# Softmax row totals of the last half-batch rerouted through the row-sum path, with the first batch's group-mean slot moved

A Trainium2 kernel in raw Bass, reviewed for correctness before it was run.

## The reference

~~~python
import numpy as np
import jax
import jax.numpy as jnp
def _softmax(x, axis=-1):
    return jax.nn.softmax(x, axis=axis)
def _gelu(x):
    return jax.nn.gelu(x, approximate=True)
def _silu(x):
    return jax.nn.silu(x)
def _sigmoid(x):
    return jax.nn.sigmoid(x)
def _layernorm(x, axis=-1, eps=1e-5):
    m = jnp.mean(x, axis=axis, keepdims=True)
    v = jnp.var(x, axis=axis, keepdims=True)
    return (x - m) / jnp.sqrt(v + eps)
def _scatter_add(tgt, idx, src, axis=0):
    return tgt.at[idx].add(src)
def _segment_sum(src, seg, n):
    return jax.ops.segment_sum(src, seg, n)
kernel_name = 'mk_conv_seq_d1_conv_nchw256_8f67ee'
def setup_inputs(seed: int = 0):
    np.random.seed(seed)
    _w = jnp.asarray
    def _rec_inputs():
        import jax
        import jax.numpy as jnp
        _gk = jax.random.key(seed)
        x = 7.22e-05 + 1 * jax.random.normal(jax.random.fold_in(_gk, 1), (32, 256, 32, 32), jnp.float32)
        return x
    x = _rec_inputs()
    def _L0_conv_setup():
        import jax, jax.numpy as jnp
        import numpy as np
        GROUPS = 8
        EPS = 1e-05
        def _group_norm(x, w, b):
            B, C, H, W = x.shape
            xr = x.reshape(B, GROUPS, C // GROUPS, H, W)
            mean = xr.mean(axis=(2, 3, 4), keepdims=True)
            var = xr.var(axis=(2, 3, 4), keepdims=True)
            h = (xr - mean) * jax.lax.rsqrt(var + EPS)
            h = h.reshape(B, C, H, W)
            return h * w[None, :, None, None] + b[None, :, None, None]
        key = jax.random.key(seed)
        ks = jax.random.split(key, 4)
        B, C, H, W = (32, 256, 32, 32)
        x = jax.random.normal(ks[0], (B, C, H, W), dtype=jnp.float32)
        norm_w = jnp.ones((C,), dtype=jnp.float32)
        norm_b = jnp.zeros((C,), dtype=jnp.float32)
        qkv_w = jax.random.normal(ks[1], (3 * C, C), dtype=jnp.float32) * (1.0 / np.sqrt(C))
        qkv_b = jnp.zeros((3 * C,), dtype=jnp.float32)
        proj_w = jax.random.normal(ks[2], (C, C), dtype=jnp.float32) * (1.0 / np.sqrt(C))
        proj_b = jnp.zeros((C,), dtype=jnp.float32)
        return {'x': x, 'norm_w': norm_w, 'norm_b': norm_b, 'qkv_w': qkv_w, 'qkv_b': qkv_b, 'proj_w': proj_w, 'proj_b': proj_b}
    _L0_conv_all = _L0_conv_setup()
    _L0_conv_in = {k: v for k, v in _L0_conv_all.items() if k in ('norm_w', 'norm_b', 'qkv_w', 'qkv_b', 'proj_w', 'proj_b', )}
    del _L0_conv_all
    return {
        "x": x,
        "L0_conv_norm_w": _L0_conv_in["norm_w"],
        "L0_conv_norm_b": _L0_conv_in["norm_b"],
        "L0_conv_qkv_w": _L0_conv_in["qkv_w"],
        "L0_conv_qkv_b": _L0_conv_in["qkv_b"],
        "L0_conv_proj_w": _L0_conv_in["proj_w"],
        "L0_conv_proj_b": _L0_conv_in["proj_b"],
    }
def reference(x, L0_conv_norm_w, L0_conv_norm_b, L0_conv_qkv_w, L0_conv_qkv_b, L0_conv_proj_w, L0_conv_proj_b):
    import jax
    import jax.numpy as jnp
    def _L0_conv_ref(x, norm_w, norm_b, qkv_w, qkv_b, proj_w, proj_b):
        import jax, jax.numpy as jnp
        import numpy as np
        GROUPS = 8
        EPS = 1e-05
        def _group_norm(x, w, b):
            B, C, H, W = x.shape
            xr = x.reshape(B, GROUPS, C // GROUPS, H, W)
            mean = xr.mean(axis=(2, 3, 4), keepdims=True)
            var = xr.var(axis=(2, 3, 4), keepdims=True)
            h = (xr - mean) * jax.lax.rsqrt(var + EPS)
            h = h.reshape(B, C, H, W)
            return h * w[None, :, None, None] + b[None, :, None, None]
        B, C, H, W = x.shape
        h = _group_norm(x, norm_w, norm_b)
        qkv = jnp.einsum('bchw,oc->bohw', h, qkv_w) + qkv_b[None, :, None, None]
        q, k, v = jnp.split(qkv, 3, axis=1)
        N = H * W
        q = q.reshape(B, C, N).transpose(0, 2, 1)
        k = k.reshape(B, C, N)
        v = v.reshape(B, C, N).transpose(0, 2, 1)
        scale = C ** (-0.5)
        attn = jax.nn.softmax(jnp.einsum('bqc,bck->bqk', q, k) * scale, axis=-1)
        h = jnp.einsum('bqk,bkc->bqc', attn, v)
        h = h.transpose(0, 2, 1).reshape(B, C, H, W)
        h = jnp.einsum('bchw,oc->bohw', h, proj_w) + proj_b[None, :, None, None]
        return x + h
    def _gn(v, G=32, eps=1e-5):
        B_, C_, H_, W_ = v.shape
        g = v.reshape(B_, G, C_ // G, H_, W_)
        m = jnp.mean(g, axis=(2, 3, 4), keepdims=True)
        s = jnp.var(g, axis=(2, 3, 4), keepdims=True)
        return ((g - m) / jnp.sqrt(s + eps)).reshape(v.shape)
    def _ln_c(v, eps=1e-6):
        m = jnp.mean(v, axis=1, keepdims=True)
        s = jnp.var(v, axis=1, keepdims=True)
        return (v - m) / jnp.sqrt(s + eps)
    def _ln_t(v, eps=1e-5):
        m = jnp.mean(v, axis=-1, keepdims=True)
        s = jnp.var(v, axis=-1, keepdims=True)
        return (v - m) / jnp.sqrt(s + eps)
    def _to_tokens(v):
        B_, C_, H_, W_ = v.shape
        return v.reshape(B_, C_, H_ * W_).transpose(0, 2, 1)
    def _from_tokens(t, like):
        B_, C_, H_, W_ = like.shape
        return t.transpose(0, 2, 1).reshape(B_, C_, H_, W_)
    x = _L0_conv_ref(x, L0_conv_norm_w, L0_conv_norm_b, L0_conv_qkv_w, L0_conv_qkv_b, L0_conv_proj_w, L0_conv_proj_b)
    return x
_drawn_inputs = setup_inputs
def setup_inputs(seed=0):
    import zlib
    import numpy as np
    out = dict(_drawn_inputs(seed))
    spreads = {'L0_conv_norm_w': (1.0, 0.2),
     'L0_conv_norm_b': (0.0, 0.1),
     'L0_conv_qkv_b': (0.0, 0.1),
     'L0_conv_proj_b': (0.0, 0.1)}
    factors = {}
    for name, (base, spread) in spreads.items():
        noise = np.random.default_rng([zlib.crc32(name.encode()), seed]).standard_normal(out[name].shape)
        drawn = base * np.exp(spread * noise) if base else spread * noise
        out[name] = jnp.asarray(drawn.astype(out[name].dtype))
    for name, factor in factors.items():
        out[name] = (out[name] * factor).astype(out[name].dtype)
    return out
~~~

## The kernel before

This version passed the check below.

Parts that the change does not touch are left out, as marked.

~~~python
from contextlib import ExitStack
import concourse.bass as bass
from concourse import mybir
def attention_program(nc, x, norm_w, norm_w_cols, norm_b, qkv_w, qkv_b_cols, proj_w_t, proj_b_cols, out):
    f32, f16 = mybir.dt.float32, mybir.dt.float16
    ALU = mybir.AluOpType
    ACT = mybir.ActivationFunctionType
    AX = mybir.AxisListType
    P = 128
    B, C, HH, WW = x.shape
    N = HH * WW
    CK = C // P
    QT = N // P
    HALF_SLOTS = 2
    HALF = N // 2
    GROUP = C // 8
    EPS = 1e-5
    SCALE = float(C) ** -0.5
    TOP = 4.0
    VEC = 4096.0
    LN_P = 6.931471805599453
    VW = C + 1
    KPIECES = 2 * CK
    PIECES = KPIECES + QT
    GQ = N // HALF_SLOTS
    GT = GQ // P
    BLOCKS = 4
    PAIRS = QT // 2
    BANKS = 4
    XRING = 4
    VALUES_BEFORE = {0: 0, 2: 3, 4: 5, 6: 7}
    VALUES_BEHIND = {0: 1, 1: 2, 3: 4, 5: 6}
    KEYS_BEFORE = {4: 1, 6: 3}
    KEYS_BEHIND = {3: 0, 5: 2}
    EXP, HIGH = 0, 1
    ACT_AT = {3: ((EXP, 0), (HIGH, 0), (EXP, 1)), 4: ((HIGH, 1),), 5: ((EXP, 2), (HIGH, 2)),
              6: ((EXP, 3),), 7: ((HIGH, 3),)}
    LOW_AT = {4: 0, 5: 1, 6: 2, 7: 3}
    NORM_AT = {"statistics 0": (0, 0), "statistics 1": (0, 2), "means": (0, 4), "deviations": (0, 5),
               "squares": (0, 6), "variance": (0, 7), "normalise": (1, 0), "high 0": (1, 0), "high 1": (1, 1)}
    FIRST_NORM_AT = {"statistics 0": (0, 0), "statistics 1": (0, 1), "means": (0, 2), "deviations": (0, 3),
                     "squares": (0, 4), "variance": (0, 4), "normalise": (0, 5), "high 0": (0, 6), "high 1": (0, 7)}
    ROWSUM_HIGH, ROWSUM_LOW, TOTAL, INVERT, CHUNK0, CHUNK1 = 1, 2, 3, 4, 5, 1
    x_v = x.rearrange("b (c p) h w -> b p c (h w)", p=P)
    out_v = out.rearrange("b (c p) h w -> b p c (h w)", p=P)
    ctx = ExitStack()
    with ctx:
        def sb(name, shape, dt):
            return ctx.enter_context(nc.sbuf_tensor(name, shape, dt))
        def sem(name):
            return ctx.enter_context(nc.semaphore(name))
        ximg = sb("ximg", [P, XRING, CK, N], f32)
        norm32 = sb("norm32", [P, CK, N], f32)
        n_hi = sb("n_hi", [P, 2, CK, N], f16)
        n_lo = sb("n_lo", [P, 2, CK, N], f16)
        t_hi = sb("t_hi", [P, 2, CK, N], f16)
        t_lo = sb("t_lo", [P, 2, CK, N], f16)
        v_hi = sb("v_hi", [P, 2, QT, C], f16)
        v_lo = sb("v_lo", [P, 2, QT, C], f16)
        score = [sb(f"score{h}", [P, QT, GQ], f32) for h in range(2)]
        p_hi = [sb(f"p_hi{h}", [P, QT, GQ], f16) for h in range(2)]
        p_lo = [sb(f"p_lo{h}", [P, QT, GQ], f16) for h in range(2)]
        runmax = [sb(f"runmax{h}", [P, GQ], f32) for h in range(2)]
        maxcol = sb("maxcol", [P, GT], f32)
        maxrow = sb("maxrow", [P, GQ], f32)
        pairsum = sb("pairsum", [P, 2, GQ], f32)
        rowsum = sb("rowsum", [P, GQ], f32)
        rowsum_hi = sb("rowsum_hi", [P, GQ], f16)
        rowsum_lo = sb("rowsum_lo", [P, GQ], f16)
        inverse = sb("inverse", [P, GQ], f32)
        scaled = sb("scaled", [P, CK, GQ], f32)
# ... lines 72 to 96 left out
        ones = sb("ones", [P, P], f32)
        ones16 = sb("ones16", [P, P], f16)
        gmean = sb("gmean", [P, P], f32)
        mhalf = sb("mhalf", [P, CK], f32)
# ... lines 101 to 106 left out
        rstd = sb("rstd", [P, CK], f32)
        ckey = sb("ckey", [P, QT], f32)
        ln_p = sb("ln_p", [P, 1], f32)
        ps_s = [ctx.enter_context(nc.psum_tensor(f"ps_s{i}", [P, GQ], f32)) for i in range(BANKS)]
        ps_o = [ctx.enter_context(nc.psum_tensor(f"ps_o{i}", [P, 512], f32)) for i in range(2)]
        ps_m = ctx.enter_context(nc.psum_tensor("ps_m", [P, 512], f32))
        ps_x = ctx.enter_context(nc.psum_tensor("ps_x", [P, 512], f32))
# ... lines 114 to 159 left out
        phi_ready = sem("phi_ready")
        plo_ready = sem("plo_ready")
        added = sem("added")
        rowsum_ready = sem("rowsum_ready")
        rshi_ready = sem("rshi_ready")
        rslo_ready = sem("rslo_ready")
        total_done = sem("total_done")
        inverse_ready = sem("inverse_ready")
        values_done = sem("values_done")
        scaled_ready = sem("scaled_ready")
        res_ready = sem("res_ready")
        block = ctx.enter_context(nc.Block())
        def count(b, j):
            return b * QT + (j + 1)
        def tile_count(b, h, k):
            return b * (2 * QT) + (h * QT + k + 1)
        def pair_count(b, h, p):
            return b * (2 * PAIRS) + (h * PAIRS + p + 1)
        def group_count(b, h):
            return b * 2 + (h + 1)
        def chunk_count(b, h, c):
            return b * (2 * CK) + (h * CK + c + 1)
        def added_count(b, h, p):
            return b * (2 * (PAIRS - 1)) + (h * (PAIRS - 1) + max(p, 1))
        def before_slot(b, h):
            return (b, 0) if h else (b - 1, 1)
        def piece_count(b, i):
            return b * PIECES + (i + 1)
        class Place:
            def __init__(self, par, ring):
                self.par, self.ring = par, ring
        def places(b, par, eng=None):
            def ring(d):
                if isinstance(b, int):
                    return (b + d) % XRING
                return eng.snap((b + (XRING + d)) & (XRING - 1)) if eng is not None else None
            return {d: Place((par + d) % 2, ring(d)) for d in (-2, -1, 0, 1)}
        def all_batches(eng, batch):
            batch(0, 0, False)
            batch(1, 1, False)
            with eng.Fori(1, B // 2 - 1) as pair:
                for par in range(2):
                    batch(pair * 2 + par, par, False)
            batch(B - 2, 0, False)
            batch(B - 1, 1, True)
        def pieces_at(b, h, k, last, values_at, keys_at):
            if h == 0 and k in values_at:
                return [(0, b, KPIECES + values_at[k])]
            if h == 1 and k in keys_at and not last:
                return [(1, b + 1, keys_at[k])]
            return []
        def pieces_before(b, h, k, last):
            return pieces_at(b, h, k, last, VALUES_BEFORE, KEYS_BEFORE)
        def pieces_behind(b, h, k, last):
            return pieces_at(b, h, k, last, VALUES_BEHIND, KEYS_BEHIND)
        def piece_bank(b, i):
            if is_batch(b, 0):
                return (ps_o[0], ps_o[1], ps_m, ps_x)[i] if i < KPIECES else (ps_o[0], ps_o[1], ps_x)[(i - KPIECES) % 3]
            if is_batch(b, 1) and i < KPIECES:
                return (ps_o[0], ps_o[1], ps_x)[i % 3]
            return ps_x
        def norm_stage(name, b, h, k, last):
            return not last and (FIRST_NORM_AT if is_batch(b, 0) else NORM_AT)[name] == (h, k)
        def is_batch(b, n):
            return isinstance(b, int) and b == n
        @block.sync
        def _(sp):
# ... lines 227 to 262 left out
        def _(pool):
# ... lines 264 to 276 left out
            def take_maximum(b, h, p):
# ... lines 278 to 280 left out
                nc.gpsimd.tensor_tensor(two, two, maxrow[:, :].unsqueeze(1).broadcast_to([P, 2, GQ]),
                                        ALU.subtract).then_inc(shifted, 1)
            def add_pairs(b, h):
                for p in range(1, PAIRS):
                    pool.wait_ge(prob_ready, pair_count(b, h, p))
                    if p > 1:
                        pool.wait_ge(added, added_count(b, h, p - 1))
                    first = score[h][:, 0:2, :] if p == 1 else pairsum[:, :, :]
                    nc.gpsimd.tensor_tensor(pairsum[:, :, :], first, score[h][:, 2 * p:2 * p + 2, :],
                                            ALU.add).then_inc(added, 1)
            def fold_sum(b, h):
                pool.wait_ge(added, added_count(b, h, PAIRS - 1))
                nc.gpsimd.tensor_tensor(rowsum[:, :], pairsum[:, 0, :], pairsum[:, 1, :],
                                        ALU.add).then_inc(rowsum_ready, 1)
            def batch(b, par, last):
                w = places(b, par)
                first = is_batch(b, 0)
                if not first:
                    for p in range(PAIRS):
                        take_maximum(b - 1, 1, p)
                    add_pairs(b - 1, 1)
                if not last:
                    inverse_deviation(b + 1)
                if not first:
                    fold_sum(b - 1, 1)
                if not last:
                    split_low(w[1], b + 1, 0)
                    if first:
                        split_low(w[1], b + 1, 1)
                take_maximum(b, 0, 0)
                take_maximum(b, 0, 1)
                if not last and not first:
                    split_low(w[1], b + 1, 1)
                take_maximum(b, 0, 2)
                take_maximum(b, 0, 3)
                add_pairs(b, 0)
                fold_sum(b, 0)
            inverse_deviation(0)
            pool.wait_ge(amax_ready, 1)
            nc.gpsimd.partition_all_reduce(top[:, :], amax[:, 0:2], P, bass.bass_isa.ReduceOp.max).then_inc(top_ready, 1)
            all_batches(pool, batch)
            for p in range(0, PAIRS, 2):
                take_maximum(B - 1, 1, p)
        @block.scalar
        def _(act):
            def split_high(w, b, h):
                act.wait_ge(n32_ready, h + 1 if is_batch(b, 0) else (b + 1) * CK)
                at = slice(h * HALF, (h + 1) * HALF)
                nc.scalar.activation(n_hi[:, w.par, :, at], norm32[:, :, at], ACT.Copy).then_inc(nhi_ready, 1)
            def piece(w, b, i):
                act.wait_ge(piece_done, piece_count(b, i))
                bank = piece_bank(b, i)
                if i < KPIECES:
                    m, h = i % CK, i // CK
                    nc.scalar.activation(t_hi[:, w.par, m, h * HALF:(h + 1) * HALF], bank[:, :],
                                         ACT.Identity, bias=vecs[:, m:m + 1]).then_inc(piece_hi, 1)
                else:
                    nc.scalar.activation(v_hi[:, w.par, i - KPIECES, 0:C], bank[:, 0:C],
                                         ACT.Copy).then_inc(piece_hi, 1)
            def copy_scores(b, h, k):
                act.wait_ge(scores_done, tile_count(b, h, k))
                if h == 0:
                    act.wait_ge(c_ready, count(b, k))
                nc.scalar.activation(score[h][:, k, :], ps_s[k % BANKS][:, :], ACT.Identity,
                                     bias=ckey[:, k:k + 1]).then_inc(copied, 1)
            def copy_maximum(b, h):
                act.wait_ge(maxb_done, group_count(b, h))
                nc.scalar.activation(maxrow[:, :], ps_m[:, :], ACT.Copy).then_inc(maxrow_ready, 1)
            def rowsum_high(b, h):
                act.wait_ge(rowsum_ready, group_count(b, h))
                nc.scalar.activation(rowsum_hi[:, :], rowsum[:, :], ACT.Copy).then_inc(rshi_ready, 1)
            def exponent(b, h, p):
                two = slice(2 * p, 2 * p + 2)
                if is_batch(b, B - 1) and h == 1 and p % 2:
                    act.wait_ge(last_shifted, p // 2 + 1)
                elif is_batch(b, B - 1) and h == 1:
                    act.wait_ge(shifted, pair_count(b, h, p // 2))
                else:
                    act.wait_ge(shifted, pair_count(b, h, p))
                nc.scalar.activation(score[h][:, two, :], score[h][:, two, :], ACT.Exp, bias=ln_p[:, :],
                                     scale=unscale[:, 0:1]).then_inc(prob_ready, 1)
            def probability_high(b, h, p):
                two = slice(2 * p, 2 * p + 2)
                act.wait_ge(prob_ready, pair_count(b, h, p))
                nc.scalar.activation(p_hi[h][:, two, :], score[h][:, two, :], ACT.Copy).then_inc(phi_ready, 1)
            def batch(b, par, last):
                first = is_batch(b, 0)
                w = places(b, par)
                for h in range(2):
                    before = (b, 0) if h else (b - 1, 1)
                    softmax = not (first and h == 0)
                    for k in range(QT):
                        if k == 0 and not first:
                            act.wait_ge(plo_ready, pair_count(b - 1, h, PAIRS - 1))
                        if k in (0, 4, 6) and not first:
                            act.wait_ge(added, added_count(b - 1, h, k // 2))
# ... lines 377 to 381 left out
                        for half in range(2):
                            if norm_stage(f"high {half}", b, h, k, last):
                                split_high(w[1], b + 1, half)
                        if k == 1 and softmax:
                            copy_maximum(*before)
                        if k == ROWSUM_HIGH and not first:
                            rowsum_high(b - 1, h)
                        if softmax:
                            for kind, pair in ACT_AT.get(k, ()):
                                (exponent, probability_high)[kind](*before, pair)
            act.wait_ge(w2_done, 1)
            act.wait_ge(small_loaded, 5 * 16)
            for k in range(CK):
                nc.scalar.activation(w32[:, k, :], ps_s[1][:, k * C:(k + 1) * C], ACT.Copy,
                                     scale=nw_cols[:, k:k + 1]).then_inc(w32_ready, 1)
            w0 = places(0, 0)
            split_high(w0[0], 0, 0)
            act.wait_ge(scale_ready, 1)
            nc.scalar.activation(m_hi[:, :, :], m32[:, :, :], ACT.Copy, scale=factor[:, 0:1]).then_inc(whi_ready, 1)
            split_high(w0[0], 0, 1)
            nc.scalar.activation(w2_hi[:, :, 0:C], w32[:, :, :], ACT.Copy, scale=factor[:, 1:2]).then_inc(whi_ready, 1)
            act.wait_ge(w_ready, 1)
            for i in range(KPIECES):
                piece(w0[0], 0, i)
            all_batches(act, batch)
            rowsum_high(B - 1, 0)
            copy_maximum(B - 1, 1)
            for p in range(PAIRS):
                exponent(B - 1, 1, p)
                probability_high(B - 1, 1, p)
        @block.vector
        def _(dve):
            steps = [0]
            def step(ins):
                steps[0] += 1
                ins.then_inc(dstep, 1)
            def settle():
                dve.wait_ge(dstep, steps[0])
            V = nc.vector
            def channel_stats(w, b, c):
                if c == 0:
                    dve.wait_ge(x_loaded, (b + 1) * 16)
                for h in range(2):
                    V.bn_stats(stats[:, c, h, :], ximg[:, w.ring, c, h * HALF:(h + 1) * HALF])
                V.drain()
                V.bn_aggr(chan[:, c, :], stats[:, c, :, :].rearrange("p h s -> p (h s)")).then_inc(chan_ready, 1)
            def deviations(b):
                dve.wait_ge(gmean_done, b + 1)
                V.tensor_copy(grp[:, :, :].rearrange("p c s -> p (c s)"), ps_m[:, 0:2 * CK]).then_inc(grp_ready, 1)
                dve.wait_ge(grp_ready, b + 1)
                V.tensor_tensor(dev[:, :], chan[:, :, 0], grp[:, :, 0], ALU.subtract).then_inc(devstep, 1)
                dve.wait_ge(devstep, b + 1)
                V.tensor_tensor(dev2[:, :], dev[:, :], dev[:, :], ALU.mult).then_inc(dev_ready, 1)
            def variance(b):
                dve.wait_ge(gvar_done, b + 1)
                V.scalar_tensor_tensor(out=var[:, :], in0=ps_m[:, 0:CK], scalar=EPS, in1=grp[:, :, 1],
                                       op0=ALU.add, op1=ALU.add).then_inc(var_ready, 1)
            def normalise(w, b):
                dve.wait_ge(rstd_ready, b + 1)
                for c in range(CK):
                    V.tensor_scalar(norm32[:, c, :], ximg[:, w.ring, c, :], grp[:, c, 0:1],
# ... lines 443 to 456 left out
            def maximum(b, h, k):
                dve.wait_ge(copied, tile_count(b, h, k))
                if k == 0:
                    V.tensor_scalar(runmax[h][:, :], ps_s[0][:, :], ckey[:, 0:1], None, ALU.add).then_inc(maxed, 1)
                else:
                    dve.wait_ge(maxed, tile_count(b, h, k - 1))
                    V.scalar_tensor_tensor(out=runmax[h][:, :], in0=ps_s[k % BANKS][:, :], scalar=ckey[:, k:k + 1],
                                           in1=runmax[h][:, :], op0=ALU.add, op1=ALU.max).then_inc(maxed, 1)
            def reduce_maxima(b, h):
# ... lines 466 to 468 left out
            def prob_low(b, h, p):
                two = slice(2 * p, 2 * p + 2)
                dve.wait_ge(phi_ready, pair_count(b, h, p))
                V.tensor_tensor(p_lo[h][:, two, :], score[h][:, two, :], p_hi[h][:, two, :],
                                ALU.subtract).then_inc(plo_ready, 1)
            def rowsum_low(b, h):
                dve.wait_ge(rshi_ready, group_count(b, h))
                V.tensor_tensor(rowsum_lo[:, :], rowsum[:, :], rowsum_hi[:, :], ALU.subtract).then_inc(rslo_ready, 1)
            def invert(b, h, bank):
                dve.wait_ge(total_done, group_count(b, h))
                V.reciprocal(inverse[:, :], bank[:, :]).then_inc(inverse_ready, 1)
            def result(w, b, h, c, bank):
                dve.wait_ge(values_done, chunk_count(b, h, c))
                dve.wait_ge(inverse_ready, group_count(b, h))
                V.scalar_tensor_tensor(out=scaled[:, c, :], in0=bank[:, :], scalar=unscale[:, 1:2],
# ... lines 484 to 489 left out
            def batch(b, par, last):
                first, second = is_batch(b, 0), is_batch(b, 1)
                w = places(b, par, dve)
                for h in range(2):
                    before = (b, 0) if h else (b - 1, 1)
                    softmax = not (first and h == 0)
                    for k in range(QT):
                        if k == ROWSUM_LOW and not first:
                            rowsum_low(b - 1, h)
                        if k == INVERT and not first:
                            invert(b - 1, h, ps_o[1])
# ... lines 501 to 511 left out
                        for c in range(CK):
                            if norm_stage(f"statistics {c}", b, h, k, last):
                                channel_stats(w[1], b + 1, c)
                        if norm_stage("deviations", b, h, k, last):
                            deviations(b + 1)
                        if norm_stage("variance", b, h, k, last):
                            variance(b + 1)
# ... lines 519 to 525 left out
            for g in range(P // GROUP):
                at = slice(g * GROUP, (g + 1) * GROUP)
                V.memset(gmean[at, at], 1.0 / GROUP).then_inc(gmean_ready, 1)
            V.memset(ones16[:, :], 1.0).then_inc(ones_ready, 1)
            step(V.memset(nw_cols[:, 2 * CK:], 1.0))
            dve.wait_ge(qkv_loaded, 16)
# ... lines 532 to 546 left out
            for k in range(CK):
                step(V.scalar_tensor_tensor(out=m32[:, k, :], in0=ps_s[0][:, k * C:(k + 1) * C],
                                            scalar=nw_cols[:, k:k + 1], in1=nw[:, :], op0=ALU.mult, op1=ALU.mult))
            settle()
# ... lines 551 to 554 left out
            step(V.tensor_tensor(bout[:, :], ps_x[:, 5:5 + CK], pb[:, :], ALU.add))
            deviations(0)
            settle()
            step(V.tensor_reduce(amax[:, 2:3], vec32[:, 0:2 * CK], AX.X, ALU.max, apply_absolute_value=True))
# ... lines 559 to 593 left out
                                   in1=m_hi[:, :, :].rearrange("p k c -> p (k c)"),
                                   op0=ALU.mult, op1=ALU.subtract).then_inc(w_ready, 1)
            normal_low(1)
            settle()
            c_cols = vecs[:, CK:2 * CK].unsqueeze(2)
            step(V.tensor_copy(w2_hi[:, :, C:VW], c_cols))
            dve.wait_ge(whi_ready, 2)
            V.scalar_tensor_tensor(out=w2_lo[:, :, 0:C], in0=w32[:, :, :], scalar=factor[:, 1:2],
                                   in1=w2_hi[:, :, 0:C], op0=ALU.mult, op1=ALU.subtract)
            settle()
            V.tensor_tensor(w2_lo[:, :, C:VW], c_cols, w2_hi[:, :, C:VW], ALU.subtract).then_inc(w_ready, 1)
            for i in range(KPIECES):
                piece(w0[0], 0, i)
            all_batches(dve, batch)
            wl = places(B, 0)
            result(wl[-2], B - 2, 1, 1, ps_o[1])
            reduce_maxima(B - 1, 1)
            rowsum_low(B - 1, 0)
            dve.wait_ge(maxrow_ready, group_count(B - 1, 1))
            for p in range(1, PAIRS, 2):
                two = score[1][:, 2 * p:2 * p + 2, :]
                V.tensor_tensor(two, two, maxrow[:, :].unsqueeze(1).broadcast_to([P, 2, GQ]),
                                ALU.subtract).then_inc(last_shifted, 1)
            invert(B - 1, 0, ps_s[3])
            prob_low(B - 1, 1, 0)
            result(wl[-1], B - 1, 0, 0, ps_o[0])
            prob_low(B - 1, 1, 1)
            result(wl[-1], B - 1, 0, 1, ps_o[1])
            prob_low(B - 1, 1, 2)
            prob_low(B - 1, 1, 3)
            invert(B - 1, 1, ps_s[2])
            for c in range(CK):
                result(wl[-1], B - 1, 1, c, ps_s[c])
        @block.tensor
        def _(pe):
            T = nc.tensor
            def split_product(dst, ah, al, bh, bl, chunks):
                n = 0
                for k in range(chunks):
                    for lhs, rhs in ((ah, bh), (ah, bl), (al, bh)):
                        n += 1
                        last = T.matmul(dst, lhs(k), rhs(k), start=(n == 1), stop=(n == 3 * chunks))
                return last
            def group_means(b):
                pe.wait_ge(chan_ready, (b + 1) * CK)
                T.matmul(ps_m[:, 0:2 * CK], gmean[:, :], chan[:, :, :].rearrange("p c s -> p (c s)"),
                         start=True, stop=True).then_inc(gmean_done, 1)
            def group_deviation(b):
                pe.wait_ge(dev_ready, b + 1)
                T.matmul(ps_m[:, 0:CK], gmean[:, :], dev2[:, :], start=True, stop=True).then_inc(gvar_done, 1)
            def piece(w, b, i):
                if is_batch(b, 0) and i < KPIECES:
                    pass
                elif is_batch(b, 0):
                    pe.wait_ge(piece_lo, piece_count(b, i - 4 if i < KPIECES + 2 else i - 3))
                elif is_batch(b, 1) and i < KPIECES:
                    pe.wait_ge(piece_lo, piece_count(b, i - 3) if i >= 3 else piece_count(b - 1, PIECES - 1))
                elif i > 0:
                    pe.wait_ge(piece_lo, piece_count(b, i - 1))
                else:
                    pe.wait_ge(piece_lo, piece_count(b - 1, PIECES - 1))
                bank = piece_bank(b, i)
                if i < KPIECES:
                    m, h = i % CK, i // CK
                    pe.wait_ge(nlo_ready, b * 2 + (h + 1))
                    at = slice(h * HALF, (h + 1) * HALF)
                    split_product(bank[:, :],
# ... lines 661 to 667 left out
            def scores(w, b, h, k, fresh):
                if not (fresh and k < BANKS):
                    pe.wait_ge(maxed, tile_count(b, h, k - BANKS))
                at = slice(k * P, (k + 1) * P)
                queries = slice(h * GQ, (h + 1) * GQ)
                split_product(ps_s[k % BANKS][:, :],
                              lambda c: t_hi[:, w.par, c, at], lambda c: t_lo[:, w.par, c, at],
                              lambda c: n_hi[:, w.par, c, queries], lambda c: n_lo[:, w.par, c, queries],
                              CK).then_inc(scores_done, 1)
            def transpose_maxima(b, h):
                pe.wait_ge(maxed, tile_count(b, h, QT - 1))
                for t in range(GT):
                    last = T.transpose(ps_m[:, t * P:(t + 1) * P], runmax[h][:, t * P:(t + 1) * P], ident[:, :])
                last.then_inc(maxt_done, 1)
            def spread_maxima(b, h):
                pe.wait_ge(maxcol_ready, group_count(b, h))
                for t in range(GT):
                    last = T.transpose(ps_m[:, t * P:(t + 1) * P], maxcol[:, t:t + 1].broadcast_to([P, P]), ident[:, :])
                last.then_inc(maxb_done, 1)
            def values_of_tile(dst, w, h, c, k, first, end):
                vh, vl = (v[:, w.par, k, c * P:(c + 1) * P] for v in (v_hi, v_lo))
                T.matmul(dst, vh, p_hi[h][:, k, :], start=first, stop=False)
                T.matmul(dst, vh, p_lo[h][:, k, :], start=False, stop=False)
                return T.matmul(dst, vl, p_hi[h][:, k, :], start=False, stop=end)
            def values(w, b, h, i):
                c, half = i // 2, i % 2
                if i == 0:
                    pe.wait_ge(plo_ready, pair_count(b, h, PAIRS - 1))
                if i == 0 and not (is_batch(b, 0) and h == 0):
                    pe.wait_ge(scaled_ready, chunk_count(b, h, c) - CK)
                if i == 2 and not (is_batch(b, B - 1)):
                    pe.wait_ge(inverse_ready, group_count(b, h))
                if i == 2 and is_batch(b, B - 1):
                    pe.wait_ge(scaled_ready, chunk_count(b, h, c) - CK)
                for k in range(half * QT // 2, (half + 1) * QT // 2):
                    last = values_of_tile(ps_o[c][:, :], w, h, c, k, k == 0, k == QT - 1)
                if half:
                    last.then_inc(values_done, 1)
            def total(b, h, bank):
                pe.wait_ge(rslo_ready, group_count(b, h))
                if bank is ps_o[1] and not (is_batch(b, 0) and h == 0):
                    pe.wait_ge(scaled_ready, chunk_count(b, h, 1) - CK)
                T.matmul(bank[:, :], ones16[:, :], rowsum_hi[:, :], start=True, stop=False)
                T.matmul(bank[:, :], ones16[:, :], rowsum_lo[:, :], start=False, stop=True).then_inc(total_done, 1)
            def batch(b, par, last):
                first = is_batch(b, 0)
                w = places(b, par)
                for h in range(2):
                    before = (b, 0) if h else (b - 1, 1)
                    softmax = not (first and h == 0)
                    for k in range(QT):
                        for d, of, i in pieces_before(b, h, k, last):
                            piece(w[d], of, i)
                        if first and h == 0 and k == 0:
                            pe.wait_ge(piece_lo, KPIECES)
                        scores(w[0], b, h, k, first and h == 0)
                        if k == 0 and softmax:
                            if h == 1 and not last:
                                pe.wait_ge(var_ready, b + 2)
                            transpose_maxima(*before)
                        for d, of, i in pieces_behind(b, h, k, last):
                            piece(w[d], of, i)
                        if norm_stage("means", b, h, k, last):
                            if not first:
                                pe.wait_ge(maxrow_ready, group_count(b - 1, 1))
                            group_means(b + 1)
                        if norm_stage("squares", b, h, k, last):
# ... lines 735 to 737 left out
                        if k % 2 == 1 and not first:
                            if k == TOTAL:
                                total(b - 1, h, ps_o[1])
                            values(w[-1], b - 1, h, k // 2)
            pe.wait_ge(qkv_loaded, 16)
            for bank, first, rhs, done in ((ps_s[0], CK, wqkv, m_done), (ps_s[1], 2 * CK, wpt, w2_done)):
                if rhs is wpt:
                    pe.wait_ge(projw_loaded, 16)
                for m in range(CK):
                    for k in range(CK):
                        last = T.matmul(bank[:, m * C:(m + 1) * C], wqkv[:, first + k, m * P:(m + 1) * P],
                                        rhs[:, k, :], start=(k == 0), stop=(k == CK - 1))
                last.then_inc(done, 1)
            pe.wait_ge(biases_ready, CK)
            for m in range(CK):
                at = slice(m * P, (m + 1) * P)
                for col, lhs, bias in ((m, lambda k: wqkv[:, k, at], CK),
                                       (CK + m, lambda k: wqkv[:, CK + k, at], 0),
                                       (5 + m, lambda k: wpt[:, k, at], 2 * CK)):
                    for k in range(CK):
                        T.matmul(ps_x[:, col:col + 1], lhs(k), bfold[:, bias + k:bias + k + 1],
                                 start=(k == 0), stop=(k == CK - 1))
            for k in range(CK):
                last = T.matmul(ps_x[:, 4:5], bq_wide[:, k, :], bfold[:, CK + k:CK + k + 1],
                                start=(k == 0), stop=(k == CK - 1))
            last.then_inc(vec_done, 1)
            pe.wait_ge(gmean_ready, P // GROUP)
            group_means(0)
            group_deviation(0)
            pe.wait_ge(w_ready, 1)
            w0 = places(0, 0)
            for i in range(KPIECES):
                piece(w0[0], 0, i)
            pe.wait_ge(w_ready, 2)
            pe.wait_ge(ident_ready, 1)
            pe.wait_ge(ones_ready, 1)
            all_batches(pe, batch)
            wl = places(B, 0)
            transpose_maxima(B - 1, 1)
            values(wl[-1], B - 1, 0, 0)
            spread_maxima(B - 1, 1)
            values(wl[-1], B - 1, 0, 1)
            total(B - 1, 0, ps_s[3])
            values(wl[-1], B - 1, 0, 2)
            values(wl[-1], B - 1, 0, 3)
            def total_of_pair(p):
                pe.wait_ge(plo_ready, pair_count(B - 1, 1, p))
                for k in (2 * p, 2 * p + 1):
                    T.matmul(ps_s[2][:, :], ones16[:, :], p_hi[1][:, k, :], start=(k == 0), stop=False)
                    last = T.matmul(ps_s[2][:, :], ones16[:, :], p_lo[1][:, k, :], start=False, stop=(k == QT - 1))
                return last
            def values_of_tiles(c, tiles):
                for k in tiles:
                    last = values_of_tile(ps_s[c][:, :], wl[-1], 1, c, k, k == 0, k == QT - 1)
                return last
            for p in range(PAIRS - 2):
                total_of_pair(p)
                for c in range(CK):
                    values_of_tiles(c, range(2 * p, 2 * p + 2))
            total_of_pair(PAIRS - 2)
            total_of_pair(PAIRS - 1).then_inc(total_done, 1)
            for c in range(CK):
                values_of_tiles(c, range(QT - 4, QT)).then_inc(values_done, 1)
def kernel(x, L0_conv_norm_w, L0_conv_norm_b, L0_conv_qkv_w, L0_conv_qkv_b, L0_conv_proj_w, L0_conv_proj_b):
    import numpy as np
    import concourse.bacc as bacc
    from concourse import mybir as mb
    from concourse.bass_utils import run_bass_kernel_spmd
    nc = bacc.Bacc("TRN2", target_bir_lowering=False, num_devices=1)
    host = {
        "x": x,
        "norm_w": L0_conv_norm_w,
        "norm_w_cols": np.asarray(L0_conv_norm_w).reshape(2, 128).T,
        "norm_b": L0_conv_norm_b,
        "qkv_w": L0_conv_qkv_w,
        "qkv_b": np.asarray(L0_conv_qkv_b).reshape(6, 128).T,
        "proj_w_t": np.asarray(L0_conv_proj_w).T,
        "proj_b": np.asarray(L0_conv_proj_b).reshape(2, 128).T,
    }
    arrays, args = {}, []
    for name, a in host.items():
        a = np.ascontiguousarray(a)
        arrays[f"in_{name}"] = a
        args.append(nc.dram_tensor(f"in_{name}", a.shape, mb.dt.from_np(a.dtype), kind="ExternalInput").ap())
    args.append(nc.dram_tensor("out_0", x.shape, mb.dt.float32, kind="ExternalOutput").ap())
    attention_program(nc, *args)
    r = run_bass_kernel_spmd(nc, [arrays], core_ids=[0])
    return r.results[0]["out_0"]
~~~

## The change

The tail used to form the last group's softmax denominators with sixteen ones-matmuls over `p_hi` and `p_lo`. The change uses the path every other group takes. GpSimd adds the probability tiles into `rowsum`, ScalarE and VectorE split that into fp16 high and low parts, and two matmuls in `total` spread it over the partitions, saving TensorE work at the end. In batch 0 the group-mean matmul for batch 1 is issued one tile later, so TensorE need not wait as early for the statistics.

~~~diff
--- before.py
+++ after.py
@@ -37,9 +37,9 @@
               6: ((EXP, 3),), 7: ((HIGH, 3),)}
     LOW_AT = {4: 0, 5: 1, 6: 2, 7: 3}
     NORM_AT = {"statistics 0": (0, 0), "statistics 1": (0, 2), "means": (0, 4), "deviations": (0, 5),
                "squares": (0, 6), "variance": (0, 7), "normalise": (1, 0), "high 0": (1, 0), "high 1": (1, 1)}
-    FIRST_NORM_AT = {"statistics 0": (0, 0), "statistics 1": (0, 1), "means": (0, 2), "deviations": (0, 3),
+    FIRST_NORM_AT = {"statistics 0": (0, 0), "statistics 1": (0, 1), "means": (0, 3), "deviations": (0, 3),
                      "squares": (0, 4), "variance": (0, 4), "normalise": (0, 5), "high 0": (0, 6), "high 1": (0, 7)}
     ROWSUM_HIGH, ROWSUM_LOW, TOTAL, INVERT, CHUNK0, CHUNK1 = 1, 2, 3, 4, 5, 1
     x_v = x.rearrange("b (c p) h w -> b p c (h w)", p=P)
     out_v = out.rearrange("b (c p) h w -> b p c (h w)", p=P)
@@ -320,8 +320,10 @@
             nc.gpsimd.partition_all_reduce(top[:, :], amax[:, 0:2], P, bass.bass_isa.ReduceOp.max).then_inc(top_ready, 1)
             all_batches(pool, batch)
             for p in range(0, PAIRS, 2):
                 take_maximum(B - 1, 1, p)
+            add_pairs(B - 1, 1)
+            fold_sum(B - 1, 1)
         @block.scalar
         def _(act):
             def split_high(w, b, h):
                 act.wait_ge(n32_ready, h + 1 if is_batch(b, 0) else (b + 1) * CK)
@@ -408,8 +410,9 @@
             copy_maximum(B - 1, 1)
             for p in range(PAIRS):
                 exponent(B - 1, 1, p)
                 probability_high(B - 1, 1, p)
+            rowsum_high(B - 1, 1)
         @block.vector
         def _(dve):
             steps = [0]
             def step(ins):
@@ -620,8 +623,9 @@
             prob_low(B - 1, 1, 1)
             result(wl[-1], B - 1, 0, 1, ps_o[1])
             prob_low(B - 1, 1, 2)
             prob_low(B - 1, 1, 3)
+            rowsum_low(B - 1, 1)
             invert(B - 1, 1, ps_s[2])
             for c in range(CK):
                 result(wl[-1], B - 1, 1, c, ps_s[c])
         @block.tensor
@@ -779,26 +783,20 @@
             values(wl[-1], B - 1, 0, 1)
             total(B - 1, 0, ps_s[3])
             values(wl[-1], B - 1, 0, 2)
             values(wl[-1], B - 1, 0, 3)
-            def total_of_pair(p):
-                pe.wait_ge(plo_ready, pair_count(B - 1, 1, p))
-                for k in (2 * p, 2 * p + 1):
-                    T.matmul(ps_s[2][:, :], ones16[:, :], p_hi[1][:, k, :], start=(k == 0), stop=False)
-                    last = T.matmul(ps_s[2][:, :], ones16[:, :], p_lo[1][:, k, :], start=False, stop=(k == QT - 1))
-                return last
-            def values_of_tiles(c, tiles):
-                for k in tiles:
-                    last = values_of_tile(ps_s[c][:, :], wl[-1], 1, c, k, k == 0, k == QT - 1)
+            def values_of_pairs(c, pairs):
+                for p in pairs:
+                    pe.wait_ge(plo_ready, pair_count(B - 1, 1, p))
+                    for k in (2 * p, 2 * p + 1):
+                        last = values_of_tile(ps_s[c][:, :], wl[-1], 1, c, k, k == 0, k == QT - 1)
                 return last
             for p in range(PAIRS - 2):
-                total_of_pair(p)
                 for c in range(CK):
-                    values_of_tiles(c, range(2 * p, 2 * p + 2))
-            total_of_pair(PAIRS - 2)
-            total_of_pair(PAIRS - 1).then_inc(total_done, 1)
+                    values_of_pairs(c, (p,))
+            total(B - 1, 1, ps_s[2])
             for c in range(CK):
-                values_of_tiles(c, range(QT - 4, QT)).then_inc(values_done, 1)
+                values_of_pairs(c, (PAIRS - 2, PAIRS - 1)).then_inc(values_done, 1)
 def kernel(x, L0_conv_norm_w, L0_conv_norm_b, L0_conv_qkv_w, L0_conv_qkv_b, L0_conv_proj_w, L0_conv_proj_b):
     import numpy as np
     import concourse.bacc as bacc
     from concourse import mybir as mb
~~~

## The check

The check is the build for the chip, then a run in the instruction-level simulator with its race detector on. The run must end, and the outputs must be finite and agree with the reference within bounds. The ways it can end:

A. it passes
B. a data race: two accesses to the same memory (SBUF, PSUM or DRAM) that nothing orders, a PSUM bank conflict among them
C. a semaphore race: a wait that different increments can meet, or an increment or clear that is not ordered with a wait and can change what the wait sees
D. deadlock or hang: instructions wait on each other for ever, whether the build finds the cycle, the simulator stops, or the run times out
E. NaN or inf turns up in an output or on the way
F. wrong values: finite, but they differ from the reference by more than the check allows
G. a read of memory that was never written or still holds another tile's data, or an access out of bounds
H. the build refuses the kernel: no space, an operand or instruction that the hardware rules do not allow, or a check of the builder such as low-precision accumulation
I. the chip stops the program with an error

## The review, before the run

B = 32, QT = 8, PAIRS = 4, CK = 2. "The last group" is (31, 1).

**Moved "means" slot.** At k = 3 TensorE issues `scores(0,0,3)`, which is fresh and has no `maxed` wait. It then issues value piece 4 (i = 8), which waits for `piece_lo` 6, and then `group_means(1)`.
- `group_means(1)` needs `chan_ready` 4, which VectorE supplies at k = 1.
- VectorE's `deviations(1)`, also at k = 3, waits for `gmean_done` 2. TensorE needs nothing from VectorE after that point to supply it, so there is no cycle.
- `ps_m` was last used by K-piece 2, and `pe.wait_ge(piece_lo, KPIECES)` closes that use. The squares matmul at k = 4 still waits for `dev_ready`. Safe.

**Counts in the tail.**
- `added` stands at 189 after (31,0) and reaches 192. `fold_sum` waits for 192.
- `rowsum_ready`, `rshi_ready`, `rslo_ready` and `total_done` each go from 63 to 64, and each waiter asks for 64.
- GpSimd waits on ScalarE's `prob_ready`, ScalarE on `rowsum_ready`, VectorE on `rshi_ready`, TensorE on `rslo_ready`. The chain is acyclic, so no hang.

**`score[1]` and `pairsum`.** `add_pairs` waits for `prob_ready` of pair p, and ScalarE finishes pairs in order. After Exp everyone only reads `score[1]`. `pairsum` is private to GpSimd. Its last reader, `fold_sum(31,0)`, was observed by ScalarE in `rowsum_high(31,0)` before the exponents. Safe.

**`rowsum`.** `fold_sum(31,1)` overwrites it.
- The ScalarE reader `rowsum_high(31,0)` precedes the exponents in program order.
- The VectorE reader `rowsum_low(31,0)` precedes the subtractions that increment `last_shifted`. Exponent 1 waits on `last_shifted`, and GpSimd waits on the resulting `prob_ready`. Ordered.

**`rowsum_lo`.** `rowsum_low(31,1)` overwrites what `total(31,0)` read. VectorE has already passed `invert(B - 1, 0, ps_s[3])`, which waits for `total_done` 63. Ordered.

**`rowsum_hi`.** This place deserves the least trust. `rowsum_high(B - 1, 1)` on ScalarE overwrites the one buffer that TensorE reads in `total(B - 1, 0, ps_s[3])`. ScalarE's only wait there is `act.wait_ge(rowsum_ready, group_count(b, h))`. Tracing backwards from that wait:
- `rowsum_ready` 64 comes from GpSimd's `fold_sum`, which needs `added`, which needs `prob_ready` from ScalarE itself.
- The exponents need `shifted` from GpSimd and `last_shifted` from VectorE.
- VectorE increments `last_shifted` before `invert(B - 1, 0, ps_s[3])`, so before it has seen `total_done` 63.
- `copy_maximum(B - 1, 1)` needs `maxb_done` from `spread_maxima(B - 1, 1)`. TensorE issues that before `values(..., 0, 1)` and `total(B - 1, 0, ...)`.

The newest TensorE work ScalarE can know of is therefore `spread_maxima`, which precedes the read. No semaphore edge runs from `total(31,0)` to this write.

In the steady loop the edge comes from the following score tiles: `total(b-1,0)` at k = 3 precedes `scores_done`, which `copy_scores` waits on before the next `rowsum_high`. The tail has no score tiles. The old tail never rewrote `rowsum_hi` after (31,0).

By likely timing TensorE reads first, since four Exps and three GpSimd adds stand in between, so values would probably be right. A detector that looks for ordering should still report the write after read.

**PSUM.** `ps_s[2]` last held score tile 6. `transpose_maxima(31,1)` waits for the last `maxed`, and `maximum` waits for `copied`, so both readers are done. `total` starts with `start=True`. `ps_s[0]` and `ps_s[1]` keep their accumulation groups open in their own banks. Safe.

**`p_hi` and `p_lo`.** `values_of_pairs` waits for `plo_ready` per pair, and `prob_low` follows `phi_ready`. Safe.

**Numerics.** Exp values carry a factor of 1024, so a sum over eight tiles is at most about 8192 per partition. That fits fp16, and the high and low parts are those used for every other group.

Chances: A 14%, B 78%, C 2%, D 2%, E 1%, F 1%, G 1%, H 1%, I 0%.

Forecast: B.

## The result

The version failed with a data race.

~~~text
RaceCondition: Single-core race (core 0)
WRITE(rowsum_hi) without proper synchronization with prior op READ(rowsum_hi) which is PE instruction #9099, but this WRITE is only synchronized with PE instructions through #9086.
Prior Instruction I-4800 :  PE Matmult wait:S[rslo_ready]>=63 out=[dt.float32@ps_s3_set:[[512, 128], [1, 512]]] in=[dt.float16@rowsum_hi_set:[[512, 128], [1, 512]], dt.float16@ones16_set:[[128, 128], [1, 128]]] start_tensor_calc=True stop_tensor_calc=False tile_size=(128, 128) tile_position=(0, 0) 
Current Instruction I-1373 : ACT Activation wait:S[rowsum_ready]>=64 out=[dt.float16@rowsum_hi_set:[[512, 128], [1, 512]]] in=[dt.float32@rowsum_set:[[512, 128], [1, 512]], 0, 1, 0] func=ActivationFunctionType.Copy  update:S[rshi_ready]++1
~~~

## The repair

A later version passed the same check. Against the failing version:

~~~diff
--- before.py
+++ after.py
@@ -32,20 +32,20 @@
     VALUES_BEHIND = {0: 1, 1: 2, 3: 4, 5: 6}
     KEYS_BEFORE = {4: 1, 6: 3}
     KEYS_BEHIND = {3: 0, 5: 2}
     EXP, HIGH = 0, 1
     ACT_AT = {3: ((EXP, 0), (HIGH, 0), (EXP, 1)), 4: ((HIGH, 1),), 5: ((EXP, 2), (HIGH, 2)),
               6: ((EXP, 3),), 7: ((HIGH, 3),)}
     LOW_AT = {4: 0, 5: 1, 6: 2, 7: 3}
     NORM_AT = {"statistics 0": (0, 0), "statistics 1": (0, 2), "means": (0, 4), "deviations": (0, 5),
                "squares": (0, 6), "variance": (0, 7), "normalise": (1, 0), "high 0": (1, 0), "high 1": (1, 1)}
-    FIRST_NORM_AT = {"statistics 0": (0, 0), "statistics 1": (0, 1), "means": (0, 3), "deviations": (0, 3),
-                     "squares": (0, 4), "variance": (0, 4), "normalise": (0, 5), "high 0": (0, 6), "high 1": (0, 7)}
+    FIRST_NORM_AT = {"means": (0, 0), "deviations": (0, 1), "squares": (0, 2), "variance": (0, 2),
+                     "normalise": (0, 3), "high 0": (0, 4), "high 1": (0, 5)}
     ROWSUM_HIGH, ROWSUM_LOW, TOTAL, INVERT, CHUNK0, CHUNK1 = 1, 2, 3, 4, 5, 1
     x_v = x.rearrange("b (c p) h w -> b p c (h w)", p=P)
     out_v = out.rearrange("b (c p) h w -> b p c (h w)", p=P)
     ctx = ExitStack()
     with ctx:
         def sb(name, shape, dt):
             return ctx.enter_context(nc.sbuf_tensor(name, shape, dt))
         def sem(name):
             return ctx.enter_context(nc.semaphore(name))
@@ -213,19 +213,19 @@
         def pieces_behind(b, h, k, last):
             return pieces_at(b, h, k, last, VALUES_BEHIND, KEYS_BEHIND)
         def piece_bank(b, i):
             if is_batch(b, 0):
                 return (ps_o[0], ps_o[1], ps_m, ps_x)[i] if i < KPIECES else (ps_o[0], ps_o[1], ps_x)[(i - KPIECES) % 3]
             if is_batch(b, 1) and i < KPIECES:
                 return (ps_o[0], ps_o[1], ps_x)[i % 3]
             return ps_x
         def norm_stage(name, b, h, k, last):
-            return not last and (FIRST_NORM_AT if is_batch(b, 0) else NORM_AT)[name] == (h, k)
+            return not last and (FIRST_NORM_AT if is_batch(b, 0) else NORM_AT).get(name) == (h, k)
         def is_batch(b, n):
             return isinstance(b, int) and b == n
         @block.sync
         def _(sp):
             def load(b, place):
                 sp.dma_start(ximg[:, place, :, :], x_v[b]).then_inc(x_loaded, 16)
             def store(b, place, chunks):
                 sp.wait_ge(res_ready, chunks)
                 sp.dma_start(out_v[b], ximg[:, place, :, :]).then_inc(stored, 16)
@@ -344,18 +344,20 @@
                 if h == 0:
                     act.wait_ge(c_ready, count(b, k))
                 nc.scalar.activation(score[h][:, k, :], ps_s[k % BANKS][:, :], ACT.Identity,
                                      bias=ckey[:, k:k + 1]).then_inc(copied, 1)
             def copy_maximum(b, h):
                 act.wait_ge(maxb_done, group_count(b, h))
                 nc.scalar.activation(maxrow[:, :], ps_m[:, :], ACT.Copy).then_inc(maxrow_ready, 1)
             def rowsum_high(b, h):
                 act.wait_ge(rowsum_ready, group_count(b, h))
+                if not (is_batch(b, 0) and h == 0):
+                    act.wait_ge(total_done, group_count(b, h) - 1)
                 nc.scalar.activation(rowsum_hi[:, :], rowsum[:, :], ACT.Copy).then_inc(rshi_ready, 1)
             def exponent(b, h, p):
                 two = slice(2 * p, 2 * p + 2)
                 if is_batch(b, B - 1) and h == 1 and p % 2:
                     act.wait_ge(last_shifted, p // 2 + 1)
                 elif is_batch(b, B - 1) and h == 1:
                     act.wait_ge(shifted, pair_count(b, h, p // 2))
                 else:
                     act.wait_ge(shifted, pair_count(b, h, p))
@@ -599,20 +601,23 @@
             normal_low(1)
             settle()
             c_cols = vecs[:, CK:2 * CK].unsqueeze(2)
             step(V.tensor_copy(w2_hi[:, :, C:VW], c_cols))
             dve.wait_ge(whi_ready, 2)
             V.scalar_tensor_tensor(out=w2_lo[:, :, 0:C], in0=w32[:, :, :], scalar=factor[:, 1:2],
                                    in1=w2_hi[:, :, 0:C], op0=ALU.mult, op1=ALU.subtract)
             settle()
             V.tensor_tensor(w2_lo[:, :, C:VW], c_cols, w2_hi[:, :, C:VW], ALU.subtract).then_inc(w_ready, 1)
+            channel_stats(w0[1], 1, 0)
             for i in range(KPIECES):
                 piece(w0[0], 0, i)
+                if i == 0:
+                    channel_stats(w0[1], 1, 1)
             all_batches(dve, batch)
             wl = places(B, 0)
             result(wl[-2], B - 2, 1, 1, ps_o[1])
             reduce_maxima(B - 1, 1)
             rowsum_low(B - 1, 0)
             dve.wait_ge(maxrow_ready, group_count(B - 1, 1))
             for p in range(1, PAIRS, 2):
                 two = score[1][:, 2 * p:2 * p + 2, :]
                 V.tensor_tensor(two, two, maxrow[:, :].unsqueeze(1).broadcast_to([P, 2, GQ]),
~~~

## Which parts matter

Each of these was run through the same check:

- only the part of the repair at lines 222 to 222 (from `return not last and (FIRST_NORM_AT if is_batch(b, 0) else NORM_AT)[nam`) of the failing version: failed with a data race, as before
- only the part of the repair at lines 353 to 353 (from `nc.scalar.activation(rowsum_hi[:, :], rowsum[:, :], ACT.Copy).then_inc`) of the failing version: passed the check
- only the part of the repair at lines 608 to 610 (from `for i in range(KPIECES):`) of the failing version: failed with a data race ("RaceCondition: Single-core race (core 0) / WRITE(chan) without proper synchronization with prior op READ(chan) which is PE instruction #103, but this WRITE is only synchronized with PE instructions through #66. / Prior Instruction I-2786 :  PE Matmult wait:S[chan_ready]>=4 out=[dt.float32@ps_m_set:[[512, 128], [1, 4]]] in=[dt.float32@chan_set:[[4, 128], [1, 4]], dt.float32@gmean_set:[[128, 128], [1, 128]]] start_tensor_calc=True stop_tensor_calc=True tile_size=(128, 128) tile_position=(0, 0)  update:S[gmean_done]++1")

## Why

**The fault.** The failing version calls `rowsum_high(B - 1, 1)` at the end of ScalarE's tail. That call writes the single buffer `rowsum_hi`, and its only wait is `act.wait_ge(rowsum_ready, group_count(b, h))`. TensorE's tail reads the same buffer for the previous group in `total(B - 1, 0, ps_s[3])`. Nothing makes the write wait for that read.

**The message.** `group_count(31, 1)` is 31 · 2 + 2 = 64, so the ScalarE instruction with `rowsum_ready]>=64` is the new call. `group_count(31, 0)` is 63, so the matmul with `rslo_ready]>=63` and output `ps_s3` is the first matmul of `total(B - 1, 0, ps_s[3])`.

**The gap.** ScalarE last learns of TensorE through `copy_maximum(B - 1, 1)`, which waits for `maxb_done` from the last transpose of `spread_maxima(B - 1, 1)`. TensorE then issues `values(wl[-1], B - 1, 0, 1)`, which is four tiles of three matmuls, twelve in all, and next the first matmul of `total`. Counting on from #9086 gives 9086 + 12 + 1 = 9099, the two numbers in the message.

The rest of the chain to the write runs through GpSimd, VectorE and ScalarE. VectorE increments `last_shifted` before `invert(B - 1, 0, ps_s[3])`, so before it has seen `total_done` 63. None of the three carries later TensorE progress to ScalarE.

**Why earlier groups were clean.** In the loop, `total` at tile 3 is followed by more score tiles. ScalarE waits for those in `copy_scores` before it next calls `rowsum_high`. The tail has no score tiles, and the version before the change never rewrote `rowsum_hi` after group (31, 0).

**What removes it.** The repair adds this inside `rowsum_high`:

`act.wait_ge(total_done, group_count(b, h) - 1)`

For the last group it waits for `total_done` 63, which the second and last matmul of `total(31, 0)` raises. TensorE's read of the old `rowsum_hi`, in the first of the two matmuls, then precedes the write. This is a real ordering, not a silenced check. The guard `if not (is_batch(b, 0) and h == 0)` only skips the first group, where the wait would be for 0.

This part alone passed the check, so it is sufficient. It also clears the rest of the change under this check: the moved `"means"` slot, the tail's `add_pairs`, `fold_sum` and `rowsum_low`, and `values_of_pairs` were all still present in that run.

**What has nothing to do with it.** The `.get(name)` part alone failed as before. It only lets the repair's new `FIRST_NORM_AT` omit the two statistics entries.

The `channel_stats` calls moved into the preamble alone gave a race on `chan`. With the old table still in force, image 1's statistics are computed twice. The two early calls raise `chan_ready` to 4, so `group_means(1)` may read before batch 0 writes `chan` again.

The numbers fit. Taking six matmuls per value piece (part of that code is left out), #66 ends value piece 1 of batch 0 and #103 is `group_means(1)` after tile 3. The #66 in the quoted message shows which of the repeated writes was flagged: that of `"statistics 0"` at tile 0.

The new `FIRST_NORM_AT` table alone was not run. These parts belong together as a separate rescheduling of batch 0.

**Not settled.** Limiting the new wait to the last group, where the trace finds the gap, was not run. No run shows whether the missing wait ever changes a value.

## On a chip

It could do harm: the Trainium skill's "Trainium Architecture — The Big Picture" says engines run in parallel, synchronise only through semaphores, and that unsynchronised access to the same memory is a real hazard. If ScalarE's write overtook the read, the denominators of group (31, 0) would take high parts from group (31, 1). By the code this is unlikely, because four exponents, three GpSimd pair additions and the fold stand before the write while twelve matmuls stand before the read, but no chip run is shown.

## The review in hindsight

The review was right in letter, buffer and pair of instructions. The step that decided it was to take the one wait in `rowsum_high` and trace every semaphore behind it back to the newest TensorE instruction it implies: "The newest TensorE work ScalarE can know of is therefore `spread_maxima`, which precedes the read." The tool's #9086 and #9099 fit that to the instruction.

It also asked why the same function had been safe in the loop, and found that the ordering came from later score tiles, which the tail lacks. Treating `rowsum_lo` separately paid off too: VectorE has already passed a wait for `total_done` 63 when it rewrites that buffer, so only the high half races.

Its finding that the moved `"means"` slot was harmless is borne out by the run in which the `rowsum_high` wait alone passed. No real flaw shows.

## What to carry to other kernels

When a loop's helper is called once more in an epilogue, list each buffer it overwrites and find the semaphore edge from that buffer's last reader to the new write. In a loop that edge may come by accident from other work, such as later tiles the writer waits for, and it vanishes where that work stops. Waiting for new input to be ready does not by itself show that the old output has been read. A wait on the reader's completion count, one less than the current group's, closed the gap here.
